# A change to a kernel

A Trainium2 kernel in raw Bass. Each change is traced through the code before it is run; then its result is given, and at the end why.

## The inputs

From the reference program:

~~~python
kernel_name = 'mk_decoder_postln_d1_seqx_r4_80c8ec'
~~~

The reference program's inputs, by name, type and shape:

~~~text
x: float32 [2, 512, 1024]
ctx_4096: float32 [2, 1024, 1024]
L0_attn_Wq: float32 [1024, 32, 32]
L0_attn_bq: float32 [32, 32]
L0_attn_Wk: float32 [1024, 32, 8]
L0_attn_bk: float32 [32, 8]
L0_attn_Wv: float32 [1024, 32, 8]
L0_attn_bv: float32 [32, 8]
L0_xattn_x1_scale: float32 [1]
L0_xattn_x1_zp: float32 [1]
L0_xattn_x2_scale: float32 [1]
L0_xattn_x2_zp: float32 [1]
L0_ffn_gate_w: float32 [1024, 8]
L0_ffn_up_w: float32 [1024, 2048]
L0_ffn_down_w: float32 [2048, 1024]
L0_ffn_fc1_w: float32 [1024, 512]
L0_ffn_fc2_w: float32 [512, 1024]
L0_ffn_expert_w: float32 [512, 512]
L0_ffn_ln_gamma: float32 [1024]
L0_ffn_ln_beta: float32 [1024]
~~~

## The kernel

This version passes the check below. Parts that the changes do not touch are left out, as marked.

~~~python
from contextlib import ExitStack
import concourse.bass as bass
from concourse import mybir
F32 = mybir.dt.float32
F32R = mybir.dt.float32r
BF16 = mybir.dt.bfloat16
ALU = mybir.AluOpType
ACT = mybir.ActivationFunctionType
AX = mybir.AxisListType
P = 128
BATCH, SEQ, EMB = 2, 512, 1024
TOKENS = BATCH * SEQ
TILES = TOKENS // P
HEADS, GROUPS = 32, 8
REP = HEADS // GROUPS
HD = EMB // HEADS
GD = GROUPS * HD
QKV = 3 * GD
KT = EMB // P
CTX = 1024
HID, LAT, EXPERTS = 2048, 512, 8
BANK = 512
NH = EMB // BANK
NG = P // 16
JQ = 4
TQ = 4
BT = SEQ // P
EPS = 1e-5
QMAX, QMID = 255.0, 128.0
XS = 4
XR = 3
MT = LAT // P
MAGIC = 1.5 * 2.0 ** 23
def split_products(stationary, moving):
    (s_hi, s_lo), (m_hi, m_lo) = stationary, moving
    return ((s_hi, m_hi), (s_hi, m_lo), (s_lo, m_hi))
def attention_and_cross(nc, so, args, x2_dram, w2_dram):
    w_hi, w_lo, ident = so["w_hi"], so["w_lo"], so["ident"]
    maskj, maskt, qp = so["maskj"], so["maskt"], so["quant"]
    CK = CTX // P
    with ExitStack() as ctx:
        sb = lambda name, shape, dt: ctx.enter_context(nc.sbuf_tensor(name, shape, dt))
        ps = lambda name, shape, dt: ctx.enter_context(nc.psum_tensor(name, shape, dt))
        sem = lambda name: ctx.enter_context(nc.semaphore(name))
# ... lines 45 to 61 left out
        with nc.sbuf_tensor("q2", [P, BATCH, CK, EMB], BF16) as q2:
# ... lines 63 to 90 left out
        xk = [x.rearrange("p (t c) -> p t c", t=BT) for x in xk_slots]
        gate_raw = bias[:, BT * P:BT * P + KT * EXPERTS].rearrange("p (k e) -> p k e", k=KT)
        gate_hi, gate_lo = so["gate_st"][:, :, 0:EXPERTS], so["gate_st"][:, :, EXPERTS:2 * EXPERTS]
        x2T_ps = [tr_ps[:, BT * i:BT * (i + 1)].rearrange("p t c -> p (t c)") for i in range(2)]
        u_raw = so["u_raw"][:].rearrange("p (i k c) -> p i k c", i=2, k=KT)
# ... lines 96 to 112 left out
        S = {**so["sem"], **{n: sem(n) for n in names}}
# ... lines 114 to 128 left out
            def load_x(t):
                if t >= 2:
                    sp.wait_ge(S["xT_ready"], t - 1)
                sp.dma_start(x_sb[:, t % 2], x_tiles[t]).then_inc(x_in[t % 2], 16)
# ... lines 133 to 135 left out
            def load_w(k):
                sp.dma_start(wq_raw(k), wq[k]).then_inc(wraw_in[k], 16)
                sp.dma_start(wkv_raw(k)[:, 0:GD], wk[k]).then_inc(wraw_in[k], 16)
                sp.dma_start(wkv_raw(k)[:, GD:2 * GD], wv[k]).then_inc(wraw_in[k], 16)
            def store_w2(rows):
                for l in rows:
                    sp.wait_ge(S["w2_evac"], NH * (l + 1))
                    sp.dma_start(w2_dram[l * P:(l + 1) * P, :], w2_sb[l]).then_inc(w2_stored, 16)
# ... lines 144 to 344 left out
            def softmax_exp(t):
                act.wait_ge(S["sub_done"], t + 1)
                act.activation(sm[:, t % 2], sm[:, t % 2], ACT.Exp, scale=float(HD) ** -0.5).then_inc(S["exp_done"], 1)
# ... lines 348 to 354 left out
            def q1T_out(t):
                act.wait_ge(S["q1T_ready"], t + 1)
                if t >= 2:
                    act.wait_ge(S["xa_ready"], t - 1)
                act.activation(q1T[:, t % 2], q1T_ps, ACT.Copy).then_inc(S["q1T_done"], 1)
            def quantise_a(t):
                act.wait_ge(S["x1_done"], t + 1)
                if t >= 1:
                    act.wait_ge(S["q1_done"], t)
                act.activation(y_sb[:], res[:, t % XR], ACT.Relu, bias=qp[:, 1:2], scale=qp[:, 4:5]).then_inc(S["relu_done"], 1)
            def quantise_b(t):
                act.wait_ge(S["magic_done"], t + 1)
                if t >= 2:
                    act.wait_ge(S["q1T_ready"], t - 1)
                act.activation(q1[:, t % 2], y_sb[:], ACT.Identity, bias=so["unmagic"][:], accum_out=rowsum[:, t % 4:t % 4 + 1]).then_inc(S["q1_done"], 1)
            def xT_hi_out(t):
                act.wait_ge(S["xT_ready"], t + 1)
                if t >= 2:
                    act.wait_ge(S["qkv_ready"], t - 1)
                act.activation(xT_hi[:, t % 2], tr_ps[:], ACT.Copy).then_inc(S["xT_hi_done"], 1)
            def load_ctx(s):
                for c in ctx_tiles(s):
                    if c >= 2:
                        act.wait_ge(S["c_done"], c - 1)
                    act.dma_start(c_sb[:, c % 2], c_tiles[c]).then_inc(c_in[c % 2], 16)
            def ctx_a(c):
                act.wait_ge(c_in[c % 2], 16 * (c // 2 + 1))
                act.activation(c_sb[:, c % 2], c_sb[:, c % 2], ACT.Relu, bias=qp[:, 3:4], scale=qp[:, 5:6]).then_inc(S["c_relu"], 1)
            def ctx_b(c):
                act.wait_ge(S["c_magic"], c + 1)
                act.activation(q2[:, c // CK, c % CK], c_sb[:, c % 2], ACT.Identity, bias=so["unmagic"][:]).then_inc(S["c_done"], 1)
            def split_w(k):
                act.wait_ge(S["wq_summed"], k + 1)
                act.activation(part(w_hi[:, k], 0, 1), wq_sum(k).rearrange("p (c g d) -> p c g d", c=1, g=GROUPS), ACT.Copy)
                act.activation(part(w_hi[:, k], 1, 3),
                               wkv_raw(k).rearrange("p (c d g) -> p c g d", c=2, g=GROUPS),
                               ACT.Copy).then_inc(S["w_hi_done"], 1)
            def cross_out(t):
                act.wait_ge(S["xa_ready"], t + 1)
                act.wait_ge(S["rowterm_done"], t + 1)
                if t >= 1:
                    act.wait_ge(S["x2pre_done"], t)
                act.activation(xa_out[:], xa_ps[:], ACT.Identity, bias=rowterm[:, t % 4:t % 4 + 1], scale=qp[:, 6:7]).then_inc(S["xa_evac"], 1)
            def x2T_hi_out(k):
                act.wait_ge(S["x2T_ready"], k + 1)
                if k == 0:
                    act.wait_ge(S["qkv_ready"], TILES)
                act.activation(x2T_hi[:, k], x2T_ps[k % 2], ACT.Copy).then_inc(S["x2T_hi_done"], 1)
            def split_u(i):
                act.wait_ge(u_in[i], 16)
                act.wait_ge(S["av_ready"], TILES)
                act.activation(so["u_hi"][:, i], u_raw[:, i], ACT.Copy).then_inc(S["u_hi_done"], 1)
            def expert_hi(m):
                act.wait_ge(S["exT_ready"], m + 1)
                if m == 0:
                    act.wait_ge(S["qkv_ready"], TILES)
                act.activation(exT_hi[:, m], qkv_ps[:, m % 2 * BANK:(m % 2 + 1) * BANK], ACT.Copy).then_inc(S["exT_hi_done"], 1)
            def fc2_hi_out(m):
                act.wait_ge(fc2_in[m], 16)
                if m == 0:
                    act.wait_ge(S["xa_ready"], BT)
                act.activation(fc2_hi[:, m], fc2_raw[m], ACT.Copy).then_inc(S["fc2_hi_done"], 1)
            def w2_out(q):
                act.wait_ge(S["w2_ready"], q + 1)
                if q == 0:
                    act.wait_ge(S["fc2_lo_done"], MT)
                act.activation(w2_sb[q // NH][:, (q % NH) * BANK:(q % NH + 1) * BANK], qkv_ps[:, (q % NH) * BANK:(q % NH + 1) * BANK],
                               ACT.Copy).then_inc(S["w2_evac"], 1)
# ... lines 423 to 497 left out
            def normalise(t, first, rstd_done, done):
                slot = t % 2 + (0 if first else 2)
                dve.wait_ge(rstd_done, t + 1)
                dve.tensor_scalar(res[:, t % XR], res[:, t % XR], mv[:, slot, 0:1], rstd[:, slot:slot + 1],
                                  ALU.subtract, ALU.mult).then_inc(done, 1)
            def cross_residual(t):
                dve.wait_ge(S["xa_evac"], t + 1)
                dve.wait_ge(S["x1col_done"], t + 1)
                dve.tensor_tensor(res[:, t % XR], res[:, t % XR], xa_out[:], ALU.add).then_inc(S["x2pre_done"], 1)
            def last_stats(t):
                dve.wait_ge(S["x2pre_done"], t + 1)
                stats(t, False, S["st2_done"], S["mv2_done"])
# ... lines 510 to 517 left out
            def values_transpose(t):
                dve.wait_ge(pg_in[t % 2], 16 * NG * (t // 2 + 1))
                if t >= 2:
                    dve.wait_ge(S["v_bd_done"], t - 1)
                dve.transpose(vT[:, t % 2], pg[:, t % 2, :, 2]).then_inc(S["vT_done"], 1)
# ... lines 523 to 532 left out
            def residual(t):
                dve.wait_ge(res_in[t % XR], 16 * (t // XR + 1))
                dve.wait_ge(o_in[t % 2], 16 * NG * (t // 2 + 1))
                x = res[:, t % XR].rearrange("p (d g r) -> p d g r", g=GROUPS, r=REP)
                o = o_tok[:, t % 2].rearrange("p (g d) -> p d g", g=GROUPS).unsqueeze(3).to_broadcast([P, HD, GROUPS, REP])
                dve.tensor_tensor(x, x, o, ALU.add).then_inc(S["pre_done"], 1)
            def first_stats(t):
                dve.wait_ge(S["pre_done"], t + 1)
                stats(t, True, S["st1_done"], S["mv1_done"])
# ... lines 542 to 548 left out
            def prepare_lo(k):
                dve.wait_ge(S["w_hi_done"], k + 1)
                dve.wait_ge(S["wq_summed"], k + 1)
                dve.tensor_tensor(part(w_lo[:, k], 0, 1), wq_sum(k).rearrange("p (c g d) -> p c g d", c=1, g=GROUPS),
                                  part(w_hi[:, k].bitcast(F32), 0, 1), ALU.subtract).then_inc(S["wq_lo_done"], 1)
            def constants():
                dve.wait_ge(S["ident_done"], 1)
                dve.tensor_reduce(maskj[:], ident[:].rearrange("p (j r) -> p j r", j=JQ), AX.X, ALU.add).then_inc(S["masks_done"], 1)
                dve.tensor_reduce(maskt[:], ident[:].rearrange("p (j t g) -> p t j g", j=JQ, t=TQ), AX.XY, ALU.add).then_inc(S["masks_done"], 1)
                dve.tensor_copy(so["ident_bf"][:], ident[:]).then_inc(S["masks_done"], 1)
# ... lines 559 to 575 left out
            def x2T_lo_out(k):
                dve.wait_ge(S["x2T_hi_done"], k + 1)
                dve.tensor_tensor(x2T_lo[:, k], x2T_ps[k % 2], x2T_hi[:, k].bitcast(F32), ALU.subtract).then_inc(S["x2T_lo_done"], 1)
            def split_u(i):
                dve.wait_ge(S["u_hi_done"], i + 1)
                dve.wait_ge(S["scores_ready"], TILES)
                dve.wait_ge(S["exT_ready"], MT)
                dve.tensor_tensor(so["u_lo"][:, i], u_raw[:, i], so["u_hi"][:, i].bitcast(F32), ALU.subtract).then_inc(S["u_lo_done"], 1)
            def expert_lo(m):
                dve.wait_ge(S["exT_hi_done"], m + 1)
                dve.tensor_tensor(exT_lo[:, m], qkv_ps[:, m % 2 * BANK:(m % 2 + 1) * BANK], exT_hi[:, m].bitcast(F32), ALU.subtract).then_inc(S["exT_lo_done"], 1)
            def fc2_lo_out(m):
                dve.wait_ge(S["fc2_hi_done"], m + 1)
                dve.tensor_tensor(fc2_lo[m], fc2_raw[m], fc2_hi[:, m].bitcast(F32), ALU.subtract).then_inc(S["fc2_lo_done"], 1)
            def column_term(b):
                dve.wait_ge(S["col_ready"], b + 1)
                if b:
                    dve.wait_ge(S["x1col_done"], b * BT)
                dve.tensor_scalar(col[:], xa_ps[:], qp[:, 9:10], qp[:, 11:12], ALU.add, ALU.mult).then_inc(S["col_done"], 1)
            def softmax_sum(t):
                dve.wait_ge(S["exp_done"], t + 1)
                dve.tensor_reduce(s_sum[:, t % 2], sm[:, t % 2], AX.X, ALU.add).then_inc(S["sum_done"], 1)
                dve.wait_ge(S["sum_done"], t + 1)
                dve.reciprocal(s_rec[:, t % 2], s_sum[:, t % 2]).then_inc(S["rec_done"], 1)
            def magic(t):
                dve.wait_ge(S["relu_done"], t + 1)
                dve.tensor_scalar(y_sb[:], y_sb[:], QMAX, MAGIC, ALU.min, ALU.add).then_inc(S["magic_done"], 1)
            def ctx_magic(c):
                dve.wait_ge(S["c_relu"], c + 1)
                dve.tensor_scalar(c_sb[:, c % 2], c_sb[:, c % 2], QMAX, MAGIC, ALU.min, ALU.add).then_inc(S["c_magic"], 1)
            def qkv_out(t):
                dve.wait_ge(S["qkv_ready"], t + 1)
                if t >= 2:
                    dve.wait_ge(pg_in[t % 2], 16 * NG * (t // 2))
                dve.tensor_tensor(qkv_sb[:, t % 2], qkv_ps[:, 0:QKV], bias[:], ALU.add).then_inc(S["qkv_evac"], 1)
            def xT_lo_out(t):
                dve.wait_ge(S["xT_hi_done"], t + 1)
                dve.tensor_tensor(xT_lo[:, t % 2], tr_ps[:], xT_hi[:, t % 2].bitcast(F32), ALU.subtract).then_inc(S["xT_lo_done"], 1)
            def softmax_transpose(t):
                dve.wait_ge(S["norm_done"], t + 1)
                if t >= 2:
                    dve.wait_ge(S["av_ready"], t - 1)
                dve.transpose(smT[:, t % 2].rearrange("p n c -> p (n c)"), sm[:, t % 2].rearrange("p n c -> p (n c)")).then_inc(S["smT_done"], 1)
# ... lines 619 to 633 left out
                    softmax_transpose(s - 2)
                    x2T_lo_out(4)
                    x2T_lo_out(5)
                    fc2_lo_out(2)
                    fc2_lo_out(3)
                    collect(s - 2)
                    x2T_lo_out(6)
                    x2T_lo_out(7)
                if s == TILES + 2:
                    first_stats(s - 3)
                    normalise(s - 3, True, S["rstd1_done"], S["x1_done"])
                    magic(s - 3)
                if in_range(s - 4):
                    cross_residual(s - 4)
                if in_range(s - 3) and s < TILES:
                    magic(s - 3)
                if in_range(s - 4):
                    last_stats(s - 4)
                if s == TILES:
                    softmax_transpose(s - 2)
                if s == TILES:
                    expert_lo(0)
                    expert_lo(1)
                if s in (TILES, TILES + 1):
                    first_stats(s - 3)
                if in_range(s - 1):
                    values_transpose(s - 1)
                if in_range(s - 2) and s < TILES:
                    collect(s - 2)
                if in_range(s) and s:
                    ctx_magic(ctx_tiles(s)[0])
                if s in (TILES, TILES + 1):
                    normalise(s - 3, True, S["rstd1_done"], S["x1_done"])
                if in_range(s - 4):
                    normalise(s - 4, False, S["rstd2_done"], S["x2_done"])
                if s in (TILES, TILES + 1):
                    magic(s - 3)
                if s == TILES:
                    collect(s - 2)
                if s == TILES:
                    expert_lo(2)
                    expert_lo(3)
                    x2T_lo_out(0)
                    x2T_lo_out(1)
                if in_range(s):
                    if s == 0:
                        dve.wait_ge(S["bias_done"], 1)
                    qkv_out(s)
                if in_range(s) and s:
                    ctx_magic(ctx_tiles(s)[1])
                if s == -1:
                    prepare(0)
                if in_range(s + 1):
                    xT_lo_out(s + 1)
                for c in ctx_tiles(s) if s == 0 else ():
                    ctx_magic(c)
                if in_range(s - 1):
                    softmax_max(s - 1)
                if s == TILES:
                    x2T_lo_out(2)
                    x2T_lo_out(3)
                    dve.wait_ge(S["gate_hi_done"], 1)
                    dve.tensor_tensor(gate_lo, gate_raw, gate_hi.bitcast(F32), ALU.subtract).then_inc(S["gate_lo_done"], 1)
                if s == TILES + 2:
                    for i in range(2):
                        split_u(i)
                if s == -1:
                    for k in range(1, KT + 1):
                        if k < KT:
                            prepare(k)
                        prepare_lo(k - 1)
                    quant_constants()
                    biases()
                if in_range(s - 3) and (s - 3) % BT == 0:
                    column_term((s - 3) // BT)
        @block.gpsimd
        def _(pool):
            def keys_values_lo(k):
                pool.wait_ge(wraw_in[k], 48)
                pool.wait_ge(S["w_hi_done"], k + 1)
                pool.tensor_tensor(part(w_lo[:, k], 1, 3), wkv_raw(k).rearrange("p (c d g) -> p c g d", c=2, g=GROUPS),
                                   part(w_hi[:, k].bitcast(F32), 1, 3), ALU.subtract).then_inc(S["wkv_lo_done"], 1)
            def values_diagonal(t):
                pool.wait_ge(S["vT_done"], t + 1)
                if t >= 2:
                    pool.wait_ge(S["av_ready"], t - 1)
                for j in range(JQ):
                    ins = pool.tensor_scalar(v_bd[:, t % 2, :, j, :], vT[:, t % 2], maskj[:, j:j + 1], 1.0, ALU.mult, ALU.mult)
                ins.then_inc(S["v_bd_done"], 1)
            def inverse_deviation(t, first, mv_done, ve_done, rstd_done):
                slot = t % 2 + (0 if first else 2)
                pool.wait_ge(mv_done, t + 1)
                pool.tensor_scalar(veps[:, slot:slot + 1], mv[:, slot, 1:2], EPS, 1.0, ALU.add, ALU.mult).then_inc(ve_done, 1)
                pool.wait_ge(ve_done, t + 1)
                pool.tensor_tensor(rstd[:, slot:slot + 1], veps[:, slot:slot + 1], so["neg_half"][:], ALU.pow).then_inc(rstd_done, 1)
            def softmax_scale(t):
                pool.wait_ge(S["rec_done"], t + 1)
                pool.tensor_tensor(sm[:, t % 2], sm[:, t % 2], s_rec[:, t % 2].unsqueeze(2).to_broadcast([P, NG * TQ, HD]),
                                   ALU.mult).then_inc(S["norm_done"], 1)
            def row_term(t):
                pool.wait_ge(S["q1_done"], t + 1)
                pool.tensor_scalar(rowterm[:, t % 4:t % 4 + 1], rowsum[:, t % 4:t % 4 + 1], qp[:, 10:11], 1.0, ALU.mult, ALU.mult).then_inc(S["rowterm_done"], 1)
            def keys_diagonal(t):
                pool.wait_ge(pg_in[t % 2], 16 * NG * (t // 2 + 1))
                if t >= 2:
                    pool.wait_ge(S["scores_ready"], t - 1)
                for q in range(TQ):
                    ins = pool.tensor_scalar(k_bd[:, t % 2, :, q, :], pg[:, t % 2, :, 1], maskt[:, q:q + 1], 1.0, ALU.mult, ALU.mult)
                ins.then_inc(S["k_bd_done"], 1)
            def add_column_term(t):
                if t % BT == 0:
                    pool.wait_ge(S["col_done"], t // BT + 1)
                pool.wait_ge(S["relu_done"], t + 1)
                pool.tensor_tensor(res[:, t % XR], res[:, t % XR], col[:], ALU.add).then_inc(S["x1col_done"], 1)
            pool.memset(ident[:], 0.0).then_inc(S["ident_zero"], 1)
            pool.wait_ge(S["ident_zero"], 1)
            pool.affine_select(out=ident[:], in_=ident[:], compare_op=ALU.not_equal, fill=1.0, base=0,
                               pattern=[[-1, P]], channel_multiplier=1).then_inc(S["ident_done"], 1)
            pool.memset(so["ones_bf"][:], 1.0)
            pool.memset(so["neg_half"][:], -0.5)
            pool.memset(so["unmagic"][:], -(MAGIC + QMID)).then_inc(S["consts_done"], 1)
            pool.wait_ge(S["consts_done"], 1)
            pool.wait_ge(S["masks_done"], 3)
            for k in range(KT):
                keys_values_lo(k)
            pool.wait_ge(S["quant2_done"], 1)
            for s in steps:
                if in_range(s - 2):
                    softmax_scale(s - 2)
                if in_range(s - 1) and s >= TILES:
                    keys_diagonal(s - 1)
                if s in (TILES, TILES + 1):
                    inverse_deviation(s - 4, False, S["mv2_done"], S["ve2_done"], S["rstd2_done"])
                if in_range(s - 3):
                    inverse_deviation(s - 3, True, S["mv1_done"], S["ve1_done"], S["rstd1_done"])
                if in_range(s - 1) and s < TILES:
                    keys_diagonal(s - 1)
                if in_range(s - 4) and s not in (TILES, TILES + 1):
                    inverse_deviation(s - 4, False, S["mv2_done"], S["ve2_done"], S["rstd2_done"])
                if in_range(s - 1):
                    values_diagonal(s - 1)
                if in_range(s - 3):
                    row_term(s - 3)
                    add_column_term(s - 3)
KH = HID // P
KL = LAT // P
NP = (KH + KL) // 2
UP = KH // 2
MU = 2 * NP
RD = 6
NX = 8
TAIL = 6
PHASES = ("p1", "p7", "p6", "p4", "p5", "p2", "p3")
def product_index(m, b):
    return 2 * b + m if m < 2 else 2 * m + b
def sums_at(k):
    return 2 + (3 * k + 1) // 2
def step(phase, k):
    return PHASES.index(phase) * NP + k
def feed_forward(nc, so, args, x2_dram, w2_dram, t_dram, out):
    ident = so["ident"]
    with ExitStack() as ctx:
        sb = lambda name, shape, dt: ctx.enter_context(nc.sbuf_tensor(name, shape, dt))
        ps = lambda name, shape, dt: ctx.enter_context(nc.psum_tensor(name, shape, dt))
        sem = lambda name: ctx.enter_context(nc.semaphore(name))
        x1_hi = sb("x1T_hi", [P, KT, SEQ], F32R)
        with nc.sbuf_tensor("x1T_lo", [P, KT, SEQ], F32R) as x1_lo:
            pass
        spare = sb("spare", [P, KT, SEQ], F32)
        xT_hi, xT_lo = [so["x2T_hi"], x1_hi], [so["x2T_lo"], x1_lo]
        f1b0, f2b0, f1b1, f2b1 = [sb(n, [P, NP, SEQ], F32) for n in ("f1b0", "f2b0", "f1b1", "f2b1")]
        h_block = lambda m, b: ((f1b0, f1b1), (f2b0, f2b1))[m % 2][b][:, m // 2]
        s3_own = sb("s3_own", [P, 2, SEQ], F32)
        d_raw = sb("d_raw", [P, NX, BANK], F32)
        u_raw = so["u_raw"][:].rearrange("p (i k c) -> p i k c", i=2, k=KT)
        u_hi, u_lo = so["u_hi"], so["u_lo"]
        xk = [f2b1[:, 2 + k] for k in range(KT)]
        oa = [x[:, 2 * i:2 * i + 2] for x, i in ((xT_hi[0], 0), (xT_hi[0], 1), (xT_hi[0], 2), (xT_hi[0], 3), (xT_lo[0], 0), (xT_lo[0], 1))]
        ob = [x[:, 2 * i:2 * i + 2] for x, i in ((xT_lo[0], 2), (xT_lo[0], 3), (x1_hi, 0), (x1_hi, 1), (x1_hi, 2), (x1_hi, 3))]
        s3 = [s3_own[:, 0], s3_own[:, 1]] + [spare[:, i] for i in range(4)]
        s3_of = lambda k: s3[k % len(s3)]
        flat2 = lambda x: x.rearrange("p i c -> p (i c)")
        ffn = [x[:, i] for x in (so["ffn_hi"], so["ffn_lo"], so["u_raw"][:].rearrange("p (i c) -> p i c", i=2)) for i in range(2)] \
            + [flat2(spare[:, i:i + 2]) for i in (4, 6)]
        x2b = [flat2(x[:, i:i + 2]) for x in (f2b1, f1b1) for i in (0, 2, 4, 6)]
        rT, gamma = so["hx1"][:, KT:KT + 2], flat2(so["hx1"][:, KT + 2:KT + 4])
        r_diag = so["hx2"][:, KT].rearrange("p (t c) -> p t c", t=BT)
        ones, beta = so["hx2"][:, KT + 1, 0:P], flat2(so["hx2"][:, KT + 2:KT + 4])
        lgT = [rT[0:2 * EXPERTS, b] for b in range(BATCH)]
        gate = so["gate_st"]
        lg = sb("lg", [P, BT, EXPERTS], F32)
        top = sb("top", [P, BT, 8], F32)
        r_tok = sb("r_tok", [P, BT], F32)
        stat, mv = sb("stat_f", [P, 2, NH, 6], F32), sb("mv_f", [P, 2, TILES, 2], F32)
        veps, rstd = sb("veps_f", [P, 2, TILES], F32), sb("rstd_f", [P, 2, TILES], F32)
        nbias = sb("nbias", [P, TILES], F32)
        stat_n = sb("stat_n", [P, TILES, NH, 6], F32)
        acc_b, acc_a = ps("acc_b", [P, BT, BANK], F32), ps("acc_a", [P, BT, BANK], F32)
        acc_of = lambda phase: (acc_a, acc_b)[PHASES.index(phase) % 2]
        xk_in = [sem(f"f_xk_in{i}") for i in range(KT)]
        u_in, b_in = so["u_in"], [sem("b_in0"), sem("b_in1")]
        t_st = [sem("t_st0"), sem("t_st1")]
        d_in = [sem(f"d_in{i}") for i in range(NX)]
        x2b_in = [sem(f"x2b_in{i}") for i in range(TILES)]
        const_in, out_st = sem("const_in"), sem("out_st")
        names = """x1T_ready x1T_hi_done x1T_lo_done ones_done lgT_ready lgT_done logits_ready lgc_done lg_done top_done r_done rdiag_done rT_ready rT_done
            op_used relu_done sq_done lat_done t_done s3_done s1_done s2_done s4_done oa_hi_done ob_hi_done oa_lo_done ob_lo_done d_used acc_ready
            p1s_done p7s_done du2_done du3_done dc21_done dv_done dc22_done dc11_done dc12_done
            st_done mvA_done veA_done rsA_done x2b_done gam_done res_done stB_done mvB_done veB_done rsB_done nb_done out_done""".split()
        S = {**so["sem"], **{n: sem("f_" + n) for n in names}}
        block = ctx.enter_context(nc.Block())
        up_cols, fc1_cols = [args[w].rearrange("(k p) (m c) -> m p k c", p=P, c=P) for w in ("up_w", "fc1_w")]
        def u_src(m):
            half, j = m % 2, m // 2
            return up_cols[half * UP + j] if j < UP else fc1_cols[half * (NP - UP) + j - UP]
        def d_rows(half, k):
            return args["down_w"][(half * UP + k) * P:(half * UP + k + 1) * P] if k < UP else \
                w2_dram[(half * (NP - UP) + k - UP) * P:(half * (NP - UP) + k - UP + 1) * P]
        t_rows = lambda half, k: t_dram[half][k * P:(k + 1) * P, :]
        out_rows = out.rearrange("b s e -> (b s) e")
        order = [b * BT + t for b in (1, 0) for t in range(BT)]
        half_of = lambda b, t, n: ffn[b * BT + t][:, n * BANK:(n + 1) * BANK]
        up_products = BATCH * 2 * UP
        def h_ready(eng, m, b):
            q = product_index(m, b)
            if m < 2 * UP:
                eng.wait_ge(S["sq_done"], q + 1)
            else:
                eng.wait_ge(S["lat_done"], q - up_products + 1)
        def a_ready(eng, phase, k):
            if phase == "p1":
                h_ready(eng, 2 * k, 0)
            elif phase == "p4":
                h_ready(eng, 2 * k + 1, 1)
            elif phase == "p2":
                h_ready(eng, 2 * k + 1, 0)
            else:
                eng.wait_ge(S[{"p7": "s3_done", "p6": "s2_done", "p5": "s1_done", "p3": "s4_done"}[phase]], k + 1)
        def a_raw(phase, k):
            return s3_of(k) if phase == "p7" else {"p1": f1b0, "p6": f1b0, "p5": f1b1, "p4": f2b1, "p3": f1b0, "p2": f2b0}[phase][:, k]
        def consumed(eng, s):
            if s % NP == NP - 1:
                eng.wait_ge(S["acc_ready"], (s // NP + 1) * BT)
            else:
                eng.wait_ge(S["d_used"], s // NP * (NP - 1) + s % NP + 1)
        def block1_stored(eng):
            for n in range(XR):
                eng.wait_ge(so["x2_st"][n], 16 * len(range(n, TILES, XR)))
            eng.wait_ge(so["w2_stored"], 16 * MT)
        @block.sync
        def _(sp):
            def load_xk(k):
                src = x2_dram[SEQ:2 * SEQ, k * P:(k + 1) * P].rearrange("(t p) c -> p t c", p=P)
                sp.dma_start(xk[k].rearrange("p (t c) -> p t c", c=P), src).then_inc(xk_in[k], 16)
            def load_u(m):
                sp.wait_ge(S["u_lo_done"], m - 1)
                sp.dma_start(u_raw[:, m % 2], u_src(m)).then_inc(u_in[m % 2], 16)
            def load_b(k):
                if k >= 2:
                    sp.wait_ge(t_st[k % 2], 32 * (k // 2))
                for half in range(2):
                    i = 4 * (k % 2) + 2 * half
                    sp.dma_start(flat2(d_raw[:, i:i + 2]), d_rows(half, k)).then_inc(b_in[k % 2], 16)
            def store_t(k):
                sp.wait_ge(S["t_done"], 4 * (k + 1))
                for half in range(2):
                    i = 4 * (k % 2) + 2 * half
                    sp.dma_start(t_rows(half, k), flat2(d_raw[:, i:i + 2])).then_inc(t_st[k % 2], 16)
            def load_d(phase, k):
                s = step(phase, k)
                if s == 0:
                    for i in range(2):
                        sp.wait_ge(t_st[i], 32 * NP // 2)
                if s >= NX:
                    sp.wait_ge(S["ob_lo_done"], s - NX + 1)
                rows, n = {"p1": (d_rows(0, k), 0), "p7": (t_rows(0, k), 1), "p6": (t_rows(1, k), 1), "p4": (t_rows(1, k), 0),
                           "p5": (t_rows(0, k), 0), "p2": (d_rows(1, k), 0), "p3": (d_rows(1, k), 1)}[phase]
                sp.dma_start(d_raw[:, s % NX], rows[:, n * BANK:(n + 1) * BANK]).then_inc(d_in[s % NX], 16)
            def load_x2(n):
                if n == 0:
                    sp.wait_ge(S["oa_lo_done"], step("p4", NP - 1) + 1)
                if n == BT:
                    sp.wait_ge(S["oa_lo_done"], step("p5", NP - 1) + 1)
                i = order[n]
                sp.dma_start(x2b[n], x2_dram[i * P:(i + 1) * P, :]).then_inc(x2b_in[n], 16)
            block1_stored(sp)
            for k in range(KT):
                load_xk(k)
            for m in range(2, MU):
                load_u(m)
                for k in range(NP):
                    if m == sums_at(k):
                        load_b(k)
                        if k:
                            store_t(k - 1)
                if m == 4:
                    sp.dma_start(gamma, args["ln_gamma"].partition_broadcast(P)).then_inc(const_in, 16)
                    sp.dma_start(beta, args["ln_beta"].partition_broadcast(P)).then_inc(const_in, 16)
                if m == sums_at(NP - 1) + 2:
                    store_t(NP - 1)
            for phase in PHASES:
                for k in range(NP):
                    load_d(phase, k)
                    if phase == "p5" and k == 6:
                        for n in range(BT):
                            load_x2(n)
                    if phase == "p2" and k == 8:
                        for n in range(BT, TILES):
                            load_x2(n)
            for n in range(TILES):
                i = order[n]
                sp.wait_ge(S["out_done"], n + 1)
                sp.dma_start(out_rows[i * P:(i + 1) * P, :], ffn[i]).then_inc(out_st, 16)
            sp.wait_ge(out_st, 16 * TILES)
        @block.tensor
        def _(pe):
            def transpose_x1(k):
                pe.wait_ge(xk_in[k], 16)
                if k >= 2:
                    pe.wait_ge(S["x1T_lo_done"], k - 1)
                for t in range(BT):
                    mm = pe.transpose(acc_a[:, k % 2, t * P:(t + 1) * P], xk[k][:, t * P:(t + 1) * P], ident[:])
                mm.then_inc(S["x1T_ready"], 1)
            def routing(b):
                if b:
                    pe.wait_ge(S["rT_done"], b)
                    pe.wait_ge(S["x1T_lo_done"], KT)
                else:
                    pe.wait_ge(S["x2T_lo_done"], KT)
                    pe.wait_ge(S["gate_lo_done"], 1)
                for k in range(KT):
                    pe.matmul(acc_a[0:2 * EXPERTS, 2], gate[:, k], xT_hi[b][:, k], start=(k == 0), stop=False)
                    mm = pe.matmul(acc_a[0:EXPERTS, 2], gate[:, k, 0:EXPERTS], xT_lo[b][:, k], start=False, stop=(k == KT - 1))
                mm.then_inc(S["lgT_ready"], 1)
            def transpose_logits(b):
                pe.wait_ge(S["lgT_done"], b + 1)
                if b:
                    pe.wait_ge(S["lg_done"], b)
                for t in range(BT):
                    mm = pe.transpose(acc_a[:, 3, t * 2 * EXPERTS:(t + 1) * 2 * EXPERTS], lgT[b][:, t * P:(t + 1) * P],
                                      ident[0:2 * EXPERTS, 0:2 * EXPERTS])
                mm.then_inc(S["logits_ready"], 1)
            def spread_r(b):
                pe.wait_ge(S["ones_done"], 1)
                for t in range(BT):
                    pe.wait_ge(S["rdiag_done"], b * BT + t + 1)
                    mm = pe.matmul(acc_a[:, 2, t * P:(t + 1) * P], ones, r_diag[:, t], start=True, stop=True)
                mm.then_inc(S["rT_ready"], 1)
            def product(m, b):
                q = product_index(m, b)
                if q >= 4 and q - 4 < up_products:
                    pe.wait_ge(S["relu_done"], q - 3)
                elif q >= 4:
                    pe.wait_ge(S["lat_done"], q - 4 - up_products + 1)
                pe.wait_ge(S["u_lo_done"], m + 1)
                for k in range(KT):
                    if b and m == 0:
                        pe.wait_ge(S["x1T_lo_done"], k + 1)
                    st = [u[:, m % 2, k] for u in (u_hi, u_lo)]
                    for i, (s, v) in enumerate(split_products(st, (xT_hi[b][:, k], xT_lo[b][:, k]))):
                        mm = pe.matmul(acc_b[:, q % 4], s, v, start=(k == 0 and i == 0), stop=(k == KT - 1 and i == 2))
                    if m < 2 and b == 0 and k % 2:
                        transpose_x1(m * 4 + k // 2)
                mm.then_inc(S["op_used"], 1)
            def tile_step(phase, k, t):
                s = step(phase, k)
                if k == 0:
                    if phase == "p1":
                        pe.wait_ge(S["rT_done"], BATCH)
                        pe.wait_ge(S["lg_done"], BATCH)
                    elif phase == "p7":
                        pe.wait_ge(S["lat_done"], BATCH * MU - up_products)
                    elif phase == "p6":
                        pe.wait_ge(S["p1s_done"], t + 1)
                    elif phase == "p4":
                        pe.wait_ge(S["p7s_done"], t + 1)
                    elif phase == "p5":
                        pe.wait_ge(S["du2_done"], t + 1)
                    elif phase == "p2":
                        pe.wait_ge(S["dc21_done"], t + 1)
                    else:
# ... lines 1015 to 1019 left out
                st = [oa[s % RD][:, i, t * P:(t + 1) * P] for i in range(2)]
                for i, (a, v) in enumerate(split_products(st, [ob[s % RD][:, i] for i in range(2)])):
                    mm = pe.matmul(acc_of(phase)[:, t], a, v, start=(k == 0 and i == 0), stop=(k == NP - 1 and i == 2))
                if k == NP - 1:
# ... lines 1024 to 1054 left out
        def _(act):
            def x1T_hi_out(k):
                act.wait_ge(S["x1T_ready"], k + 1)
                act.activation(x1_hi[:, k], acc_a[:, k % 2], ACT.Copy).then_inc(S["x1T_hi_done"], 1)
            def split_u(m):
                act.wait_ge(u_in[m % 2], 16 * (m // 2 + 1))
                act.wait_ge(S["op_used"], product_index(m - 2, 1) + 1)
                act.activation(u_hi[:, m % 2], u_raw[:, m % 2], ACT.Copy).then_inc(S["u_hi_done"], 1)
            def relu(m, b):
                q = product_index(m, b)
                act.wait_ge(S["op_used"], q + 1)
                act.activation(h_block(m, b), acc_b[:, q % 4], ACT.Relu).then_inc(S["relu_done"], 1)
            def square(m, b):
                act.wait_ge(S["relu_done"], product_index(m, b) + 1)
                act.activation(h_block(m, b), h_block(m, b), ACT.Square).then_inc(S["sq_done"], 1)
            def logits_out(b):
                act.wait_ge(S["lgT_ready"], b + 1)
                act.activation(lgT[b], acc_a[0:2 * EXPERTS, 2], ACT.Copy).then_inc(S["lgT_done"], 1)
            def spread_out(b):
                act.wait_ge(S["rT_ready"], b + 1)
                act.wait_ge(S["logits_ready"], b + 1)
                act.activation(rT[:, b], acc_a[:, 2], ACT.Copy).then_inc(S["rT_done"], 1)
# ... lines 1077 to 1084 left out
            def ob_hi_out(phase, k):
                s = step(phase, k)
                if 2 <= s < RD:
                    act.wait_ge(S["op_used"], product_index(MU - 1, 1) + 1)
                act.wait_ge(d_in[s % NX], 16 * (s // NX + 1))
                act.activation(ob[s % RD][:, 0], d_raw[:, s % NX], ACT.Copy).then_inc(S["ob_hi_done"], 1)
            def save(phase, b, done):
                i = PHASES.index(phase)
                for t in range(BT):
                    act.wait_ge(S["acc_ready"], i * BT + t + 1)
                    act.activation(half_of(b, t, 0), acc_of(phase)[:, t], ACT.Copy).then_inc(done, 1)
            def final_norm(n):
                i = order[n]
                act.wait_ge(S["nb_done"], n + 1)
                act.activation(ffn[i], ffn[i], ACT.Identity, bias=nbias[:, n:n + 1], scale=rstd[:, 1, n:n + 1]).then_inc(S["out_done"], 1)
# ... lines 1100 to 1140 left out
        def _(dve):
            def x1T_lo_out(k):
                dve.wait_ge(S["x1T_hi_done"], k + 1)
                dve.tensor_tensor(x1_lo[:, k], acc_a[:, k % 2], x1_hi[:, k].bitcast(F32), ALU.subtract).then_inc(S["x1T_lo_done"], 1)
            def split_u(m):
                dve.wait_ge(S["u_hi_done"], m + 1)
                dve.tensor_tensor(u_lo[:, m % 2], u_raw[:, m % 2], u_hi[:, m % 2].bitcast(F32), ALU.subtract).then_inc(S["u_lo_done"], 1)
            def latent(m, b):
                q = product_index(m, b)
                dve.wait_ge(S["op_used"], q + 1)
                dve.wait_ge(S["rT_done"], b + 1)
                dve.tensor_tensor(h_block(m, b), acc_b[:, q % 4], rT[:, b], ALU.mult).then_inc(S["lat_done"], 1)
            def route(b):
                dve.wait_ge(S["logits_ready"], b + 1)
                both = acc_a[:, 3, 0:BT * 2 * EXPERTS].rearrange("p (t h e) -> p t h e", t=BT, h=2)
                dve.tensor_copy(lg[:], both[:, :, 1]).then_inc(S["lgc_done"], 1)
                dve.wait_ge(S["lgc_done"], b + 1)
                dve.tensor_tensor(lg[:], lg[:], both[:, :, 0], ALU.add).then_inc(S["lg_done"], 1)
                dve.wait_ge(S["lg_done"], b + 1)
                for t in range(BT):
                    ins = dve.max(top[:, t], lg[:, t])
                ins.then_inc(S["top_done"], 1)
                dve.wait_ge(S["top_done"], b + 1)
# ... lines 1164 to 1168 left out
                for t in range(BT):
                    dve.tensor_scalar(r_diag[:, t], ident[:], r_tok[:, t:t + 1], None, ALU.mult).then_inc(S["rdiag_done"], 1)
            def d_sums(k):
                b11, b12, b21, b22 = [d_raw[:, 4 * (k % 2) + i] for i in range(4)]
                dve.wait_ge(b_in[k % 2], 32 * (k // 2 + 1))
                dve.tensor_tensor(b11, b12, b11, ALU.subtract).then_inc(S["t_done"], 1)
                dve.tensor_tensor(b12, b22, b12, ALU.subtract).then_inc(S["t_done"], 1)
                dve.wait_ge(S["t_done"], 4 * k + 2)
                dve.tensor_tensor(b22, b22, b11, ALU.subtract).then_inc(S["t_done"], 1)
                dve.wait_ge(S["t_done"], 4 * k + 3)
                dve.tensor_tensor(b21, b21, b22, ALU.subtract).then_inc(S["t_done"], 1)
            def h_s3(k):
                h_ready(dve, 2 * k, 0)
                h_ready(dve, 2 * k, 1)
                if 2 <= k < len(s3):
                    dve.wait_ge(S["op_used"], BATCH * MU)
                if k >= len(s3):
                    dve.wait_ge(S["oa_lo_done"], step("p7", k - len(s3)) + 1)
                dve.tensor_tensor(s3_of(k), f1b0[:, k], f1b1[:, k], ALU.subtract).then_inc(S["s3_done"], 1)
            def h_s1(k):
                dve.wait_ge(S["s3_done"], k + 1)
                h_ready(dve, 2 * k + 1, 1)
                dve.tensor_tensor(f1b1[:, k], f1b1[:, k], f2b1[:, k], ALU.add).then_inc(S["s1_done"], 1)
            def h_s2(k):
                dve.wait_ge(S["s1_done"], k + 1)
                dve.wait_ge(S["oa_lo_done"], step("p1", k) + 1)
                dve.tensor_tensor(f1b0[:, k], f1b1[:, k], f1b0[:, k], ALU.subtract).then_inc(S["s2_done"], 1)
            def h_s4(k):
                h_ready(dve, 2 * k + 1, 0)
                dve.wait_ge(S["oa_lo_done"], step("p6", k) + 1)
                dve.tensor_tensor(f1b0[:, k], f2b0[:, k], f1b0[:, k], ALU.subtract).then_inc(S["s4_done"], 1)
            def lo_out(phase, k):
                s = step(phase, k)
                dve.wait_ge(S["oa_hi_done"], s + 1)
                dve.tensor_tensor(oa[s % RD][:, 1], a_raw(phase, k), oa[s % RD][:, 0].bitcast(F32), ALU.subtract).then_inc(S["oa_lo_done"], 1)
                dve.wait_ge(S["ob_hi_done"], s + 1)
                dve.tensor_tensor(ob[s % RD][:, 1], d_raw[:, s % NX], ob[s % RD][:, 0].bitcast(F32), ALU.subtract).then_inc(S["ob_lo_done"], 1)
            def ready(phase, t):
                dve.wait_ge(S["acc_ready"], PHASES.index(phase) * BT + t + 1)
            def p6_out():
                for t in range(BT):
                    ready("p6", t)
                    dve.wait_ge(S["p1s_done"], t + 1)
                    dve.tensor_tensor(half_of(0, t, 1), acc_of("p6")[:, t], half_of(0, t, 0), ALU.add).then_inc(S["du2_done"], 1)
                for t in range(BT):
                    dve.wait_ge(S["du2_done"], t + 1)
                    dve.wait_ge(S["p7s_done"], t + 1)
                    dve.tensor_tensor(half_of(1, t, 1), half_of(0, t, 1), half_of(1, t, 0), ALU.add).then_inc(S["du3_done"], 1)
            def p4_out():
                for t in range(BT):
                    ready("p4", t)
                    dve.wait_ge(S["du3_done"], t + 1)
                    dve.tensor_tensor(half_of(1, t, 0), acc_of("p4")[:, t], half_of(1, t, 1), ALU.add).then_inc(S["dc21_done"], 1)
            def p5_out():
                for t in range(BT):
                    ready("p5", t)
                    dve.tensor_tensor(half_of(0, t, 1), acc_of("p5")[:, t], half_of(0, t, 1), ALU.add).then_inc(S["dv_done"], 1)
                for t in range(BT):
                    dve.wait_ge(S["dv_done"], t + 1)
                    dve.wait_ge(S["dc21_done"], t + 1)
                    dve.tensor_tensor(half_of(1, t, 1), acc_of("p5")[:, t], half_of(1, t, 1), ALU.add).then_inc(S["dc22_done"], 1)
            def p2_out():
                for t in range(BT):
                    ready("p2", t)
                    dve.tensor_tensor(half_of(0, t, 0), acc_of("p2")[:, t], half_of(0, t, 0), ALU.add).then_inc(S["dc11_done"], 1)
            def p3_out(t):
                ready("p3", t)
                dve.tensor_tensor(half_of(0, t, 1), acc_of("p3")[:, t], half_of(0, t, 1), ALU.add).then_inc(S["dc12_done"], 1)
            def half_stats(n, h):
                i = order[n]
                b, t = i // BT, i % BT
                dve.wait_ge(S[{(1, 1): "dc22_done", (1, 0): "dc21_done", (0, 1): "dc12_done", (0, 0): "dc11_done"}[b, h]], t + 1)
                dve.bn_stats(stat_n[:, n, h], half_of(b, t, h)).then_inc(S["st_done"], 1)
            def scale_and_add(n, halves):
                i = order[n]
                dve.wait_ge(S["st_done"], halves)
                dve.bn_aggr(mv[:, 0, n], stat_n[:, n].rearrange("p h s -> p (h s)")).then_inc(S["mvA_done"], 1)
                dve.wait_ge(S["mvA_done"], n + 1)
                dve.scalar_tensor_tensor(out=ffn[i], in0=ffn[i], scalar=mv[:, 0, n, 0:1], in1=gamma,
                                         op0=ALU.subtract, op1=ALU.mult).then_inc(S["gam_done"], 1)
                dve.wait_ge(S["gam_done"], n + 1)
                dve.wait_ge(S["rsA_done"], n + 1)
                dve.wait_ge(S["x2b_done"], n + 1)
                dve.scalar_tensor_tensor(out=ffn[i], in0=ffn[i], scalar=rstd[:, 0, n:n + 1], in1=x2b[n],
                                         op0=ALU.mult, op1=ALU.add).then_inc(S["res_done"], 1)
            def last_stats(n):
                i = order[n]
                dve.wait_ge(S["res_done"], n + 1)
                for h in range(NH):
                    ins = dve.bn_stats(stat[:, n % 2, h], ffn[i][:, h * BANK:(h + 1) * BANK])
                ins.then_inc(S["stB_done"], 1)
                dve.wait_ge(S["stB_done"], n + 1)
                dve.bn_aggr(mv[:, 1, n], stat[:, n % 2].rearrange("p h s -> p (h s)")).then_inc(S["mvB_done"], 1)
            block1_stored(dve)
            dve.memset(ones, 1.0).then_inc(S["ones_done"], 1)
            for k in range(KT):
                x1T_lo_out(k)
            route(0)
            split_u(2)
            split_u(3)
            for m in range(2, MU):
                for k in range(NP):
                    if m == sums_at(k):
                        d_sums(k)
                if m >= 2 * UP:
                    for b in range(BATCH):
                        latent(m, b)
                if m + 2 < MU:
                    split_u(m + 2)
                if m == 5:
                    route(1)
                if m == 6:
                    for k in range(2):
                        h_s3(k)
                        h_s1(k)
            for k in range(NP):
                lo_out("p1", k)
                if 2 <= k < 6:
                    h_s3(k)
                    h_s1(k)
                if k >= 6:
                    h_s2(k - 6)
            for k in range(NP):
                lo_out("p7", k)
                if k < 4:
                    h_s3(k + 6)
                    h_s1(k + 6)
                else:
                    h_s2(k)
            for k in range(NP):
                lo_out("p6", k)
                if k >= 5:
                    h_s4(k - 5)
            for k in range(NP):
                lo_out("p4", k)
                if k == 7:
                    p6_out()
            for k in range(NP):
                lo_out("p5", k)
                if k < 5:
                    h_s4(k + 5)
                if k == 7:
                    p4_out()
            for n in range(BT):
                half_stats(n, 0)
            for k in range(NP):
                lo_out("p2", k)
                if k == 7:
                    p5_out()
                    dve.wait_ge(const_in, 32)
                    for n in range(BT):
                        half_stats(n, 1)
                if k >= 8:
                    scale_and_add(k - 8, 2 * BT)
            last_stats(0)
            last_stats(1)
            for k in range(NP):
                lo_out("p3", k)
                if k == 1:
                    scale_and_add(2, 2 * BT)
                if k == 3:
                    scale_and_add(3, 2 * BT)
                    last_stats(2)
                if k == 5:
                    last_stats(3)
                if k == 7:
                    p2_out()
                    for n in range(BT, TILES):
                        half_stats(n, 0)
            for t in range(BT):
                n = BT + t
                p3_out(t)
                half_stats(n, 1)
                scale_and_add(n, 3 * BT + t + 1)
                last_stats(n)
        @block.gpsimd
        def _(pool):
            def add_beta(n):
                pool.wait_ge(x2b_in[n], 16)
                pool.tensor_tensor(x2b[n], x2b[n], beta, ALU.add).then_inc(S["x2b_done"], 1)
            def inverse_deviation(n, which, x):
                pool.wait_ge(S[f"mv{x}_done"], n + 1)
                pool.tensor_scalar(veps[:, which, n:n + 1], mv[:, which, n, 1:2], EPS, 1.0, ALU.add, ALU.mult).then_inc(S[f"ve{x}_done"], 1)
                pool.wait_ge(S[f"ve{x}_done"], n + 1)
                pool.tensor_tensor(rstd[:, which, n:n + 1], veps[:, which, n:n + 1], so["neg_half"][:], ALU.pow).then_inc(S[f"rs{x}_done"], 1)
            def last_bias(n):
                inverse_deviation(n, 1, "B")
                pool.wait_ge(S["rsB_done"], n + 1)
                pool.tensor_scalar(nbias[:, n:n + 1], mv[:, 1, n, 0:1], rstd[:, 1, n:n + 1], -1.0, ALU.mult, ALU.mult).then_inc(S["nb_done"], 1)
            block1_stored(pool)
            pool.wait_ge(const_in, 32)
            for n in range(BT):
                add_beta(n)
            inverse_deviation(0, 0, "A")
            inverse_deviation(1, 0, "A")
            last_bias(0)
            last_bias(1)
            for n in range(BT, TILES):
                add_beta(n)
            inverse_deviation(2, 0, "A")
            inverse_deviation(3, 0, "A")
            last_bias(2)
            last_bias(3)
            inverse_deviation(BT, 0, "A")
            for n in range(BT + 1, TILES):
                inverse_deviation(n, 0, "A")
                last_bias(n - 1)
            last_bias(TILES - 1)
def decoder(nc, args, out):
    x2_dram = nc.dram_tensor("x2_scratch", [TOKENS, EMB], F32, kind="Internal").ap()
    w2_dram = nc.dram_tensor("w2_scratch", [LAT, EMB], F32, kind="Internal").ap()
    t_dram = [nc.dram_tensor(n, [NP * P, EMB], F32, kind="Internal").ap() for n in ("t13_scratch", "t42_scratch")]
    with ExitStack() as ctx:
        sb = lambda name, shape, dt: ctx.enter_context(nc.sbuf_tensor(name, shape, dt))
        so = {
            "ident": sb("ident", [P, P], F32),
            "ident_bf": sb("ident_bf", [P, P], BF16),
            "ones_bf": sb("ones_bf", [P, P], BF16),
            "maskj": sb("maskj", [P, JQ], F32),
            "maskt": sb("maskt", [P, TQ], F32),
            "neg_half": sb("neg_half", [P, 1], F32),
            "unmagic": sb("unmagic", [P, 1], F32),
            "quant": sb("quant", [P, 12], F32),
            "gate_st": sb("gate_st", [P, KT, 2 * EXPERTS], F32R),
        }
        def passing(name, shape, dt, *behind):
            with nc.sbuf_tensor(name, shape, dt) as x:
                so[name] = x
                if behind:
                    passing(*behind)
        def staying(name, shape, dt):
            so[name] = sb(name, shape, dt)
        passing("w_hi", [P, KT, QKV], F32R)
        passing("x2T_hi", [P, KT, SEQ], F32R, "fc2_lo1", [P, 2, EMB], F32R)
        staying("hx1", [P, 12, SEQ], F32)
        passing("w_lo", [P, KT, QKV], F32R)
        passing("x2T_lo", [P, KT, SEQ], F32R, "fc2_lo2", [P, 2, EMB], F32R)
        staying("hx2", [P, 12, SEQ], F32)
        passing("smT", [P, 2, NG, TQ * HD], F32)
        passing("u_hi", [P, 2, KT, P], F32R)
        staying("ffn_hi", [P, 2, EMB], F32)
        passing("q_bd", [P, 2, NG, JQ, HD], F32)
        passing("u_lo", [P, 2, KT, P], F32R)
        staying("ffn_lo", [P, 2, EMB], F32)
        so["u_raw"] = sb("u_raw", [P, 2 * EMB], F32)
        names = "x2T_ready x2T_hi_done x2T_lo_done u_hi_done u_lo_done gate_hi_done gate_lo_done".split()
        so["sem"] = {n: ctx.enter_context(nc.semaphore(n)) for n in names}
        so["u_in"] = [ctx.enter_context(nc.semaphore(f"u_in{i}")) for i in range(2)]
        so["x2_st"] = [ctx.enter_context(nc.semaphore(f"x2_st{i}")) for i in range(XR)]
        so["w2_stored"] = ctx.enter_context(nc.semaphore("w2_stored"))
        attention_and_cross(nc, so, args, x2_dram, w2_dram)
        used = sorted(nc.released_uncleared_semaphores)
        nc.all_engine_barrier(sems_to_clear=range(used[0], used[-1] + 1))
        feed_forward(nc, so, args, x2_dram, w2_dram, t_dram, out)
_INS = {"x": "x", "ctx_4096": "ctx", "L0_attn_Wq": "Wq", "L0_attn_bq": "bq", "L0_attn_Wk": "Wk", "L0_attn_bk": "bk",
        "L0_attn_Wv": "Wv", "L0_attn_bv": "bv", "L0_xattn_x1_scale": "x1_scale", "L0_xattn_x1_zp": "x1_zp",
        "L0_xattn_x2_scale": "x2_scale", "L0_xattn_x2_zp": "x2_zp", "L0_ffn_gate_w": "gate_w", "L0_ffn_up_w": "up_w",
        "L0_ffn_down_w": "down_w", "L0_ffn_fc1_w": "fc1_w", "L0_ffn_fc2_w": "fc2_w", "L0_ffn_expert_w": "expert_w",
        "L0_ffn_ln_gamma": "ln_gamma", "L0_ffn_ln_beta": "ln_beta"}
def kernel(**inputs):
    import numpy as _np
    import concourse.bacc as _bacc
    from concourse import mybir as _mybir
    from concourse.bass_utils import run_bass_kernel_spmd as _run
    nc = _bacc.Bacc("TRN2", target_bir_lowering=False, num_devices=1)
    arrays, args = {}, {}
    for name, short in _INS.items():
        a = _np.ascontiguousarray(inputs[name])
        arrays[f"in_{name}_dram"] = a
        args[short] = nc.dram_tensor(f"in_{name}_dram", a.shape, _mybir.dt.from_np(a.dtype), kind="ExternalInput").ap()
    out = nc.dram_tensor("out_0_dram", (BATCH, SEQ, EMB), _mybir.dt.float32, kind="ExternalOutput").ap()
    decoder(nc, args, out)
    r = _run(nc, [arrays], core_ids=[0])
    return r.results[0]["out_0_dram"]
~~~

## The check

Each version is built for the chip and then run in the instruction-level simulator with its race detector on. The run must end, and the outputs must be finite and agree with the reference within bounds. A version can fail by a data race, a semaphore race, a deadlock, NaN or inf, wrong values, a read of memory that it has not written, or a refusal by the build. The simulator fills memory that was never written with NaN and refuses most reads of bytes that still belong to an earlier tile.

## Change 1, to the kernel above

~~~diff
--- before.py
+++ after.py
@@ -1356,6 +1356,7 @@
                 pool.wait_ge(S["rsB_done"], n + 1)
                 pool.tensor_scalar(nbias[:, n:n + 1], mv[:, 1, n, 0:1], rstd[:, 1, n:n + 1], -1.0, ALU.mult, ALU.mult).then_inc(S["nb_done"], 1)
             block1_stored(pool)
+            pool.dma_start(flat2(ob[2]), t_dram[1][0:P, :]).then_inc(const_in, 16)
             pool.wait_ge(const_in, 32)
             for n in range(BT):
                 add_beta(n)
~~~

### Trace

1. The diff has one hunk, in the gpsimd block of `feed_forward`. After `block1_stored(pool)` it adds `pool.dma_start(flat2(ob[2]), t_dram[1][0:P, :]).then_inc(const_in, 16)`. It touches the SBUF tensor behind `ob[2]`, the first 128 rows of the DRAM scratch `t_dram[1]`, and the semaphore `const_in`. `pool.wait_ge(const_in, 32)` follows it unchanged.

2. Operands. `ob` lists `(xT_lo[0], 2), (xT_lo[0], 3), (x1_hi, 0), ...`, so `ob[2]` is `x1_hi[:, 0:2]`, [128, 2, 512] in F32R. `flat2` makes it [128, 1024]. The source is [P, EMB] = [128, 1024] in F32. The shapes agree. An F32R destination counts as a cast, and the Trainium skill's DMA page allows a cast only on a GpSimd-issued DMA, which this is. No space is added. Is the operand refused? Nothing printed refuses it.

3. When can the DMA start? Pool passes `block1_stored(pool)`, which waits for `x2_st` and `w2_stored`. No wait on any semaphore of this block stands before the new line, so the transfer goes out at the very start of the second block, while SP starts `load_xk(0)`.

4. Who writes the source? `t_rows(1, 0)` is `t_dram[1][0:P, :]`, written by `store_t(0)`. That follows `sp.wait_ge(S["t_done"], 4)`. With `sums_at(0)` = 2 and `sums_at(1)` = 4, `store_t(0)` is issued at m = 4, after `load_u(2)`, `load_u(3)` and `load_u(4)`, and after `load_b(1)`. Does Pool wait for `t_st[0]`? It does not: only SP waits on `t_st`, in `load_b` and in `load_d` at s == 0. So the new read and the store of the same 512 KiB are unordered. On the likely schedule the read comes first and takes bytes no one has written, which the simulator holds as NaN.

5. Who writes the destination? `x1T_hi_out(0)` and `x1T_hi_out(1)` write `x1_hi[:, 0]` and `x1_hi[:, 1]` on ACT after `S["x1T_ready"]` reaches 1 and 2. That count comes from `transpose_x1(0)` on PE, which waits `xk_in[0]` at 16. The chain is SP load, PE transpose, ACT copy. Does it contain Pool? No link waits for the Pool DMA, and Pool waits for none of them. So the DMA write and the ACT write of the same [128, 1024] bytes are unordered.

6. The readers are exposed too. `x1T_lo_out(0)` on DVE reads `x1_hi[:, 0].bitcast(F32)` after `x1T_hi_done` 1, and `product(0, 1)` reads `xT_hi[1][:, 0]` = `x1_hi[:, 0]` after `x1T_lo_done` 1. Neither waits for `const_in`. If the DMA lands after the ACT copy, its bytes overwrite the batch 1 activations; if it lands before, ACT overwrites it and the values may be right. Either way the pair has no order. PE first reads `x1_hi` through `ob[2]` as an operand at step 2 of p1, long after `ob_hi_out` rewrites `ob[2][:, 0]`, so the intended preload serves no reader.

7. The count on `const_in`. Before the change it took 16 for gamma and 16 for beta, 32 in all. Now there are three increments of 16, 48 in all. `pool.wait_ge(const_in, 32)` can be met by the new DMA plus gamma alone, with beta still in flight, while `add_beta(0)` reads `beta`. The DVE wait before `scale_and_add` has the same value, though it stands much later. The Trainium skill's DMA page warns that in-flight DMAs sharing a semaphore can fill each other's count. The count is thus ambiguous, but gamma and beta are sent only at m = 4 on SP, after the first transposes have been copied to `x1_hi`.

8. Deadlock? The new DMA has no predecessor wait beyond the old ones, and extra increments only loosen the waits. No wait becomes unreachable.

9. Weighing. At least three faults follow from one line: unordered access to `x1_hi[:, 0:2]` and to `t_dram[1]`, a read of scratch not yet stored, and an ambiguous count on `const_in`. The `x1_hi` conflict is present on every schedule, and its second access is among the first work of the block. The semaphore conflict comes later. The unwritten read may be what is reported instead, because the DMA itself comes earlier, but whether it is unwritten depends on timing that nothing fixes. The forecast is a data race, first on `x1_hi` between the Pool DMA and `x1T_hi_out`, with the unwritten source as the main alternative.

Verdict before the run: it fails with a data race (chance of passing: 2 in 100).

### Result

The version produced NaN or inf.

~~~text
NonfiniteError: t42_scratch has 131072 nan elements, 100%
~~~

## Trying a fix

Step 4 found this fault: the 131072 NaN elements of `t42_scratch` are the 128 × 1024 of `t_dram[1][0:P, :]`, read before `store_t(0)`. The repair also orders the destination of steps 5 and 6 and separates the count of step 7.

~~~diff
--- before.py
+++ after.py
@@ -837,4 +837,5 @@
         x2b_in = [sem(f"x2b_in{i}") for i in range(TILES)]
         const_in, out_st = sem("const_in"), sem("out_st")
+        ob_in = sem("ob_in")
         names = """x1T_ready x1T_hi_done x1T_lo_done ones_done lgT_ready lgT_done logits_ready lgc_done lg_done top_done r_done rdiag_done rT_ready rT_done
             op_used relu_done sq_done lat_done t_done s3_done s1_done s2_done s4_done oa_hi_done ob_hi_done oa_lo_done ob_lo_done d_used acc_ready
@@ -1085,4 +1086,6 @@
             def ob_hi_out(phase, k):
                 s = step(phase, k)
+                if s == 2:
+                    act.wait_ge(ob_in, 16)
                 if 2 <= s < RD:
                     act.wait_ge(S["op_used"], product_index(MU - 1, 1) + 1)
@@ -1357,5 +1360,7 @@
                 pool.tensor_scalar(nbias[:, n:n + 1], mv[:, 1, n, 0:1], rstd[:, 1, n:n + 1], -1.0, ALU.mult, ALU.mult).then_inc(S["nb_done"], 1)
             block1_stored(pool)
-            pool.dma_start(flat2(ob[2]), t_dram[1][0:P, :]).then_inc(const_in, 16)
+            pool.wait_ge(t_st[0], 32)
+            pool.wait_ge(S["op_used"], BATCH * MU)
+            pool.dma_start(flat2(ob[2]), t_dram[1][0:P, :]).then_inc(ob_in, 16)
             pool.wait_ge(const_in, 32)
             for n in range(BT):
~~~

`t_st[0]` at 32 means both stores of `store_t(0)` have landed; `store_t(2)` follows SP's own wait for that count. `op_used` at 40 ends the products' reads of `x1_hi`, and ACT waits for `ob_in` before rewriting `ob[2]`. `const_in` is again 32. Pool's next work needs loads made in p5, so no cycle is visible. One more semaphore and the left-out ACT order are the remaining risks. Chance of passing: 90 in 100.

The patched version passed the check.

The pass confirms that the waits together close the NaN read and leave no reported race on `x1_hi` or `const_in`; no hunk was tested alone, and the patched version was not run on a chip. The patch cures the fault and keeps the DMA, but gives up its start ahead of the products. ACT and DVE still rewrite both halves of `ob[2]` at step 2, so nothing reads the preloaded bytes.

## Why change 1 failed

The deciding rule is the check's own: memory that was never written holds NaN. Before the change, every printed read of `t_dram` stood in `load_d`, behind SP's waits on both `t_st` semaphores at step 0. Program order on SP does not bind a DMA that Pool issues.

The NaN fill belongs to the simulator; a chip would read leftover bytes. Harm then depends on whether they land in `x1_hi[:, 0:2]` after ACT's `x1T_hi_out`. The code of the failing version does not order these two writes, so corruption is possible, but an early landing would be overwritten.

The trace in hindsight. Step 4 reached the cause, but step 9 ranked it wrongly. It placed the `x1_hi` race first, although its second access, `x1T_hi_out(0)`, waits for a load and PE transposes, while the NaN source is met when the DMA itself reads. Step 9 is right that no semaphore fixes whether the source is unwritten, but that did not make the early read doubtful: `d_sums(0)` comes on DVE only after the eight `x1T_lo_out` calls, `route(0)` and two `split_u` calls. That chain, which step 4 did not follow, puts the store far behind a DMA held only by `block1_stored(pool)`.

Step 7's count of 48 is right, but it omitted `pool.wait_ge(x2b_in[n], 16)` in `add_beta`. That wait falls very late, after p4 work, so beta has very likely landed. In the patched version the Pool write to `x1_hi` stands between the last product and ACT's rewrite at step 2, and `const_in` again reaches exactly 32.

To carry over. When an early DMA is added that reads a scratch tensor, follow the chain to that scratch's first store; if the read plainly precedes it, expect the NaN fill to be reported at the read, before a race whose second access comes later.
